# A change to a kernel

A Trainium2 kernel in raw Bass. Each change is traced through the code before it is run; then its result is given, and at the end why.

## The inputs

From the reference program:

~~~python
kernel_name = 'mk_seq_preln_d1_jaxref_r4_da95c1'
_drawn_inputs = setup_inputs
def setup_inputs(seed: int=0):
    np.random.seed(seed)
    _w = jnp.asarray
    def _L0_attn_setup():
        import jax, jax.numpy as jnp
        import numpy as np
        B, S, D = (4, 512, 256)
        key = jax.random.key(seed)
        k1, k2, k3, k4 = jax.random.split(key, 4)
        x = jax.random.normal(k1, (B, S, D), dtype=jnp.float32)
        Qw = jax.random.normal(k2, (D, D), dtype=jnp.float32) / 40
        Kw = jax.random.normal(k3, (D, D), dtype=jnp.float32) / 40
        Vw = jax.random.normal(k4, (D, D), dtype=jnp.float32) / 40
        return {'x': x, 'Qw': Qw, 'Kw': Kw, 'Vw': Vw}
    _L0_attn_in = _L0_attn_setup()
    def _L0_ffn_setup():
        import jax, jax.numpy as jnp
        import numpy as np
        D_IN, D_H, D_OUT = (256, 256, 256)
        D_MOE = 1024
        N_EXPERTS = 8
        TOP_K = 2
        key = jax.random.key(seed)
        ks = jax.random.split(key, 10)
        s = lambda d: 1.0 / np.sqrt(d)
        x = jax.random.normal(ks[0], (2, 512, D_IN), dtype=jnp.float32)
        W_in = jax.random.normal(ks[1], (D_IN, D_H), dtype=jnp.float32) * s(D_IN)
        b_in = jnp.zeros((D_H,), jnp.float32)
        W_gate = jax.random.normal(ks[2], (D_H, N_EXPERTS), dtype=jnp.float32) * s(D_H)
        b_gate = jnp.zeros((N_EXPERTS,), jnp.float32)
        W1 = jax.random.normal(ks[3], (N_EXPERTS, D_H, D_MOE), dtype=jnp.float32) * s(D_H)
        b1 = jnp.zeros((N_EXPERTS, D_MOE), jnp.float32)
        W2 = jax.random.normal(ks[4], (N_EXPERTS, D_MOE, D_H), dtype=jnp.float32) * s(D_MOE)
        b2 = jnp.zeros((N_EXPERTS, D_H), jnp.float32)
        W_out = jax.random.normal(ks[5], (D_H, D_OUT), dtype=jnp.float32) * s(D_H)
        b_out = jnp.zeros((D_OUT,), jnp.float32)
        return {'x': x, 'W_in': W_in, 'b_in': b_in, 'W_gate': W_gate, 'b_gate': b_gate, 'W1': W1, 'b1': b1, 'W2': W2, 'b2': b2, 'W_out': W_out, 'b_out': b_out}
    _L0_ffn_in = _L0_ffn_setup()
    _d = {'L0_attn_x': _L0_attn_in['x'], 'L0_attn_Qw': _L0_attn_in['Qw'], 'L0_attn_Kw': _L0_attn_in['Kw'], 'L0_attn_Vw': _L0_attn_in['Vw'], 'L0_ffn_W_in': _L0_ffn_in['W_in'], 'L0_ffn_b_in': _L0_ffn_in['b_in'], 'L0_ffn_W_gate': _L0_ffn_in['W_gate'], 'L0_ffn_b_gate': _L0_ffn_in['b_gate'], 'L0_ffn_W1': _L0_ffn_in['W1'], 'L0_ffn_b1': _L0_ffn_in['b1'], 'L0_ffn_W2': _L0_ffn_in['W2'], 'L0_ffn_b2': _L0_ffn_in['b2'], 'L0_ffn_W_out': _L0_ffn_in['W_out'], 'L0_ffn_b_out': _L0_ffn_in['b_out']}
    _x0 = _d['L0_attn_x']
    _d['L0_attn_x'] = jax.random.normal(jax.random.fold_in(jax.random.key(seed), 1), (1, 4096, 256), dtype=_x0.dtype)
    del _x0
    return _d
def setup_inputs(seed=0):
    import zlib
    import numpy as np
    out = dict(_drawn_inputs(seed))
    spreads = {'L0_ffn_b_in': (0.0, 0.1),
     'L0_ffn_b_gate': (0.0, 0.1),
     'L0_ffn_b1': (0.0, 0.1),
     'L0_ffn_b2': (0.0, 0.1),
     'L0_ffn_b_out': (0.0, 0.1)}
    factors = {}
    for name, (base, spread) in spreads.items():
        noise = np.random.default_rng([zlib.crc32(name.encode()), seed]).standard_normal(out[name].shape)
        drawn = base * np.exp(spread * noise) if base else spread * noise
        out[name] = jnp.asarray(drawn.astype(out[name].dtype))
    for name, factor in factors.items():
        out[name] = (out[name] * factor).astype(out[name].dtype)
    return out
~~~

## The kernel

This version passes the check below. Parts that the changes do not touch are left out, as marked.

~~~python
from contextlib import ExitStack
import concourse.bass as bass
from concourse import mybir
F32 = mybir.dt.float32
F32R = mybir.dt.float32r
BF16 = mybir.dt.bfloat16
I32 = mybir.dt.int32
U32 = mybir.dt.uint32
ALU = mybir.AluOpType
ACT = mybir.ActivationFunctionType
AX = mybir.AxisListType
P = 128
# ... lines 13 to 19 left out
    pe.matmul(out, w[0], m[1], start=False, stop=False)
    return pe.matmul(out, w[1], m[0], start=False, stop=stop)
# ... lines 22 to 29 stand in the diff
        [lambda h: ("ln2", h, 2)],
        [lambda h: ("fT", h)],
# ... lines 32 to 36 left out
    def ffn_group():
# ... lines 38 to 42 left out
                last_fT = out[0][1]
        if loads < NH and 2 * loads + 1 < fins and loads - 1 <= last_fT:
# ... lines 45 to 50 stand in the diff
        scores = [("qk", s, c) for c in range(nc_of(s))] if s < NT else []
        exps = []
        if 1 <= s <= NT:
            plan.append(("mx", s - 1))
            exps = [("ex", s - 1, c) for c in range(nc_of(s - 1))]
            plan += exps[:2]
            exps = exps[2:]
        if scores:
            plan.append(scores.pop(0))
        if last_pv:
            plan.append(last_pv)
            last_pv = None
        plan += [("fin", i) for i in finished]
# ... lines 64 to 66 left out
        if k < NH:
            ahead = [("xT", k)] if s % 2 == 0 else [("qm", k), ("v", k)]
        if k + 1 < NH:
            if s % 2 == 0:
                ahead = ahead + [("ln1", k + 1, 0)]
            else:
                ahead = [("ln1", k + 1, 1), ahead[0], ("ln1", k + 1, 2), ahead[1]]
# ... lines 74 to 78 left out
        for n, (j, c) in enumerate(slots):
            if scores:
                plan.append(scores.pop(0))
            plan.append(("tp", j, c))
            if exps:
                plan.append(exps.pop(0))
            if last_pv:
                plan.append(last_pv)
            last_pv = ("pv", j, c)
            upto = (n + 1) * len(ahead) // len(slots)
            plan += ahead[placed:upto] + ffn_group()
            placed = upto
# ... lines 91 to 96 stand in the diff
    S, D = x_in.shape[1], x_in.shape[2]
    E, F = W1.shape[0], W1.shape[2]
    K2 = 2
    NT = S // P
    NH = NT // 2
    DC = D // P
    CH = 4 * P
    NCH = S // CH
    HC = F // P
    TS = 2 * P
    REGION = S + TS
    NTILES = (K2 * S + E * (TS - 1)) // TS
    ROW = D + 1
    NOWHERE = 1.0e6
    SCALE = 1.0 / float(D) ** 0.5
    NS = 10
    GW = D + E
    assert D == 256 and E == 8 and F == 1024 and S % CH == 0
    x = x_in.rearrange("a s d -> (a s) d")
    y_out = out.rearrange("a s d -> (a s) d")
    xs = nc.dram_tensor("routed_rows", [E * REGION + TS, ROW], F32).ap()
    yk = nc.dram_tensor("expert_rows", [K2 * S, D], F32).ap()
    x2d = nc.dram_tensor("x_after_attention", [S, D], F32).ap()
    plan = make_plan(NT)
# ... lines 121 to 123 left out
    KINDS = ("wT", "M", "G", "xT", "qm", "v", "fT", "t", "pre")
    HILO = ("M", "xT", "qm", "v", "fT")
    job, hijob = {}, {}
    for it in plan:
        if it[0] in KINDS:
# ... lines 129 to 134 left out
    with ExitStack() as keep:
        def sbk(name, shape, dt):
            return keep.enter_context(nc.sbuf_tensor(name, shape, dt))
        def sem(name):
            return keep.enter_context(nc.semaphore(name))
        ident = sbk("ident", [P, P], F32)
        route_w = sbk("route_w", [P, NT, K2], F32)
        tile_row = sbk("tile_row", [1, NTILES], I32)
        tile_expert = sbk("tile_expert", [1, NTILES], I32)
        pad_row = sbk("pad_row", [1, E], I32)
        scores = sbk("scores", [P, NS, CH], F32)
        assert DC * F == HC * D == 4 * CH and NS >= 10
        w1r0 = scores[:, NS - 8:NS - 4, :].rearrange("p s n -> p (s n)").rearrange("p (c n) -> p c n", c=DC)
# ... lines 148 to 153 stand in the diff
            ps_s = [ctx.enter_context(nc.psum_tensor(f"ps_s{k}", [P, CH], F32)) for k in range(2)]
            ps_t = [ctx.enter_context(nc.psum_tensor(f"ps_t{k}", [P, CH], F32)) for k in range(2)]
            ps_o = [ctx.enter_context(nc.psum_tensor(f"ps_o{k}", [P, CH], F32)) for k in range(2)]
            ps_m = [ctx.enter_context(nc.psum_tensor(f"ps_m{k}", [P, CH], F32)) for k in range(2)]
            xT = [sb(f"xT{k}", [P, DC, S], F32R) for k in "hl"]
# ... lines 159 to 166 left out
            trow = sb("trow", [P, 2, K2, ROW], F32)
            Mw = [sb(f"Mw{k}", [P, DC, D], F32R) for k in "hl"]
            Vws = [sb(f"Vw{k}", [P, DC, D], F32R) for k in "hl"]
            Wi = [sb(f"Wi{k}", [P, DC, GW], F32R) for k in "hl"]
            pad = sb("pad", [P, ROW], F32)
            causal = sb("causal", [P, CH], F32)
            bin_row = sb("bin_row", [P, D], F32)
            bin_col = sb("bin_col", [P, DC], F32)
# ... lines 175 to 177 left out
            before = sb("before", [P, P], BF16)
            ones = sb("ones", [P, P], BF16)
            earlier = sb("earlier", [P, E, E], F32)
            target_i = sb("target_i", [P, NT, K2], I32)
            target = sb("target", [P, NT, K2], F32)
# ... lines 183 to 196 left out
            pick = [sb(f"pick{k}", [P, 2, E], F32) for k in range(K2)]
            prod = sb("prod", [P, K2, 2, E], F32)
            lk = sb("lk", [P, K2, 2], F32)
# ... lines 200 to 206 left out
            posf = sb("posf", [P, 2, K2], F32)
            slot = sb("slot", [P, NT, K2], U32)
            tabe = sb("tabe", [1, 4, E], F32)
            tabj = sb("tabj", [1, E, E], F32)
# ... lines 211 to 224 stand in the diff
            vchain = sem("vchain")
            pchain = sem("pchain")
            var_ready = [sem(f"var_ready{k}") for k in (1, 2)]
            log_done = [sem(f"log_done{k}") for k in (1, 2)]
            rstd_guess = [sem(f"rstd_guess{k}") for k in (1, 2)]
            ln_done = sem("ln_done")
# ... lines 231 to 236 stand in the diff
            scores_full = sem("scores_full")
            scores_out = sem("scores_out")
# ... lines 239 to 252 left out
            scattered = sem("scattered")
            tables = sem("tables")
# ... lines 255 to 261 stand in the diff
                    sp.dma_start(xn[h % 2][:], x[h * 2 * P:(h + 1) * 2 * P, :].rearrange(
# ... lines 263 to 269 stand in the diff
                for c in range(DC):
                    sp.dma_start(bin_col[:, c:c + 1],
                                 b_in[c * P:(c + 1) * P].rearrange("(p a) -> p a", a=1)).then_inc(w_in, 16)
                for h in range(1, 2):
                    load_x(h)
                for it in plan:
                    if it[0] == "xT" and it[1] + 2 < NH:
# ... lines 277 to 287 left out
                    elif it[0] == "ld2" and it[1] < NH - 1:
# ... lines 289 to 293 left out
                        sp.dma_start(xn2[:], x2d[h * 2 * P:(h + 1) * 2 * P, :].rearrange(
                            "(t p) d -> p t d", p=P)).then_inc(x2_ld, 16)
# ... lines 296 to 309 stand in the diff
            @block.gpsimd
            def _(pool):
# ... lines 312 to 316 left out
                link(pool.memset(ident[:], 0.0))
                pool.affine_select(out=ident[:], in_=ident[:], compare_op=ALU.not_equal, fill=1.0, base=0,
                                   pattern=[[-1, P]], channel_multiplier=1).then_inc(consts, 1)
                link(pool.memset(causal[:], 0.0))
                pool.affine_select(out=causal[:, CH - P:], in_=causal[:, CH - P:], compare_op=ALU.is_ge, fill=NEG,
                                   base=0, pattern=[[-1, P]], channel_multiplier=1).then_inc(consts, 1)
                link(pool.memset(before[:], 0.0))
                pool.affine_select(out=before[:], in_=before[:], compare_op=ALU.is_ge, fill=1.0, base=0,
                                   pattern=[[-1, P]], channel_multiplier=1).then_inc(consts, 1)
                pool.memset(ones[:], 1.0).then_inc(consts, 1)
                link(pool.memset(earlier[:], 0.0))
                pool.affine_select(out=earlier[:], in_=earlier[:], compare_op=ALU.is_ge, fill=1.0, base=0,
                                   pattern=[[-1, E], [1, E]], channel_multiplier=0).then_inc(consts, 1)
                pool.iota(target_i[:], pattern=[[2 * P, NT], [1, K2]], base=0,
                          channel_multiplier=2).then_inc(consts, 1)
                pool.iota(base_i[:], pattern=[[REGION, E]], base=0, channel_multiplier=0).then_inc(consts, 1)
                pool.iota(tau_i[:], pattern=[[1, NTILES]], base=0, channel_multiplier=0).then_inc(consts, 1)
                link(pool.memset(pad[:], 0.0))
                pool.memset(pad[:, D:ROW], NOWHERE).then_inc(consts, 1)
                for it in plan:
                    if it[0] == "route" and it[2] == 0:
# ... lines 338 to 341 left out
                        pool.wait_ge(wdone, 1)
                        pool.tensor_copy(trow[:, :, :, D], target[:, 2 * h:2 * h + 2, :]).then_inc(t_ready, 1)
                    elif it[0] == "place" and it[2] == 1:
# ... lines 345 to 347 left out
                        for s in range(2):
                            for k in range(K2):
                                pool.indirect_dma_start(
                                    xs, bass.IndirectOffsetOnAxis(ap=slot[:, 2 * h + s, k:k + 1], axis=0),
                                    trow[:, s, k, :], None, bounds_check=E * REGION - 1).then_inc(scattered, 16)
                pool.wait_ge(scattered, 16 * 2 * K2 * NH)
# ... lines 354 to 362 stand in the diff
                    src = ps_m[job[it] % 2][:, 0:w]
                    if len(dst.shape) == 3:
# ... lines 365 to 371 stand in the diff
                    elif it[0] == "qm":
                        hi(it, QT[it[1] % 2][0][:])
# ... lines 374 to 377 left out
                    elif it[0] == "ex":
                        _, i, c = it
# ... lines 380 to 382 left out
                        p = scores[:, g % NS, 0:w]
                        nc.scalar.activation(p, p, ACT.Exp, bias=negm[:, i:i + 1], scale=SCALE,
                                             accum_out=lsum[:, i, c:c + 1]).then_inc(exp_done, 1)
                    elif it[0] == "tp":
                        _, i, c = it
# ... lines 388 to 392 left out
                        nc.scalar.copy(PT[g % 2][0][:, 0:w], ps_t[g % 2][:, 0:w]).then_inc(pt_hi, 1)
                    elif it[0] in ("ln1", "ln2") and it[2] == 1:
# ... lines 395 to 398 left out
                        nc.scalar.activation(nw[k][:, 2, :], nw[k][:, 1, :], ACT.Exp,
                                             scale=-0.5).then_inc(rstd_guess[k], 1)
# ... lines 401 to 406 stand in the diff
                    n = job[it]
# ... lines 408 to 418 stand in the diff
                                at = ce * D + cd * P
                                last = pe.transpose(ps[:, at:at + P], wraw[it[1]][:, cd, ce * P:(ce + 1) * P],
                                                    ident[:])
                        last.then_inc(misc_full, 1)
                    elif kind == "M":
                        pe.wait_ge(misc_done, job[("wT", 1)] + 1)
                        ps = bank(it)
                        for cd in range(DC):
                            for ce in range(DC):
                                last = pe.matmul(ps[:, cd * D:(cd + 1) * D], wTr[0][:, ce, cd * P:(cd + 1) * P],
                                                 wTr[1][:, ce, :], start=(ce == 0), stop=(ce == DC - 1))
                        last.then_inc(misc_full, 1)
# ... lines 431 to 437 stand in the diff
                                last = pe.matmul(ps[:, cd * E:(cd + 1) * E], w, wg[:, ce, :],
                                                 start=(ce == 0), stop=(ce == DC - 1))
                        last.then_inc(misc_full, 1)
                    elif kind in ("xT", "fT"):
                        h = it[1]
                        if kind == "xT":
# ... lines 444 to 446 left out
                        src = xn[h % 2] if kind == "xT" else xn2
                        ps = bank(it)
                        for s in range(2):
                            for c in range(DC):
                                at = c * 2 * P + s * P
                                last = pe.transpose(ps[:, at:at + P], src[:, s, c * P:(c + 1) * P], ident[:])
                        last.then_inc(misc_full, 1)
                    elif kind == "qm":
                        h = it[1]
                        pe.wait_ge(misc_done, max(job[("xT", h)], job[("M", 0)]) + 1)
                        ps = bank(it)
                        for c2 in range(DC):
                            for c1 in range(DC):
                                last = mm3(pe, ps[:, c2 * D:(c2 + 1) * D],
                                           [m[:, c1, c2 * P:(c2 + 1) * P] for m in Mw],
                                           [t[:, c1, h * 2 * P:(h + 1) * 2 * P] for t in xT],
                                           c1 == 0, c1 == DC - 1)
# ... lines 464 to 470 stand in the diff
                                at = (2 * h + s) * P
                                last = mm3(pe, ps[:, s * D:(s + 1) * D], [t[:, c, at:at + P] for t in xT],
                                           [w[:, c, :] for w in Vws], c == 0, c == DC - 1)
                        last.then_inc(misc_full, 1)
# ... lines 475 to 481 stand in the diff
                                       [w[:, c, :] for w in Wi], c == 0, c == DC - 1)
                        last.then_inc(misc_full, 1)
                    elif kind == "pre":
                        h = it[1]
                        pe.wait_ge(sel_ready, h + 1)
                        ps = bank(it)
# ... lines 488 to 490 left out
                    elif kind == "qk":
                        _, i, c = it
                        g = chunk0[i] + c
                        w, wide = width(i, c)
                        if c == 0:
                            pe.wait_ge(misc_done, job[("qm", i // 2)] + 1)
# ... lines 497 to 499 left out
                        for d in range(DC):
                            last = mm3(pe, ps_s[g % 2][:, 0:wide], [q[:, d, at:at + P] for q in QT[i // 2 % 2]],
                                       [t[:, d, c * CH:c * CH + wide] for t in xT], d == 0, d == DC - 1)
                        last.then_inc(scores_full, 1)
                    elif kind == "tp":
                        _, i, c = it
# ... lines 506 to 510 left out
                        for k in range(w // P):
                            last = pe.transpose(ps_t[g % 2][:, k * P:(k + 1) * P],
                                                scores[:, g % NS, k * P:(k + 1) * P], ident[:])
                        last.then_inc(pt_full, 1)
                    elif kind == "pv":
                        _, i, c = it
# ... lines 517 to 529 left out
            def _(dve):
# ... lines 531 to 535 left out
                def layernorm(k, h, src, dst, ready, piece):
# ... lines 537 to 545 left out
                    elif piece == 2:
# ... lines 547 to 550 left out
                        for s in range(2):
                            last = dve.tensor_scalar(dst[:, s, :], src[s], mv[k][:, s, 0:1], y[:, s:s + 1],
                                                     ALU.subtract, ALU.mult)
                        last.then_inc(ready, 1)
                def lo(it, dst, hi_part):
                    dve.wait_ge(misc_hi, hijob[it] + 1)
                    src = ps_m[job[it] % 2][:, 0:dst.free_size()].rearrange("p (c n) -> p c n", c=dst.shape[1])
# ... lines 558 to 581 stand in the diff
                    elif kind == "M":
                        lo(it, Mw[1][:], Mw[0][:])
                    elif kind == "G":
# ... lines 585 to 587 left out
                        link(dve.tensor_copy(Wi[0][:, :, D:GW], g2))
                        dve.tensor_tensor(Wi[1][:, :, D:GW], g2, f32(Wi[0][:, :, D:GW]),
                                          ALU.subtract).then_inc(wdone, 1)
# ... lines 591 to 593 left out
                    elif kind == "ln1":
# ... lines 595 to 597 left out
                    elif kind == "ln2":
                        h = it[1]
                        if h < NH - 1:
# ... lines 601 to 608 left out
                    elif kind == "xT":
                        at = slice(it[1] * 2 * P, (it[1] + 1) * 2 * P)
                        lo(it, xT[1][:, :, at], xT[0][:, :, at])
                    elif kind == "qm":
# ... lines 613 to 619 left out
                    elif kind == "qk":
                        _, i, c = it
# ... lines 622 to 624 left out
                        if g >= NS:
                            dve.wait_ge(pt_full, g - NS + 1)
# ... lines 627 to 636 left out
                    elif kind == "tp":
                        _, i, c = it
# ... lines 639 to 641 left out
                        dve.tensor_tensor(PT[g % 2][1][:, 0:w], ps_t[g % 2][:, 0:w],
                                          f32(PT[g % 2][0][:, 0:w]), ALU.subtract).then_inc(pt_lo, 1)
# ... lines 644 to 653 left out
                    elif kind == "t":
                        _, h, s = it
                        if s == 0 and h >= 1:
                            dve.wait_ge(scattered, 16 * 2 * K2 * h)
# ... lines 658 to 671 left out
                    elif kind == "route" and it[2] == 1:
                        link(dve.tensor_reduce(rank[:], cmp[:, 0], AX.X, ALU.add))
                        dve.tensor_scalar(sel[:], rank[:], float(K2), None, ALU.is_lt).then_inc(sel_ready, 1)
# ... lines 675 to 677 left out
                    elif kind == "route":
# ... lines 679 to 682 left out
                        dve.tensor_tensor(gd[:], lk[:, 1, :], lk[:, 0, :], ALU.subtract).then_inc(gate_diff, 1)
                    elif kind == "pre":
# ... lines 685 to 691 left out
                        if it[1] == NH - 1:
                            dve.tensor_copy(pad_row[:], cnt[0:1, :]).then_inc(counted, 1)
# ... lines 694 to 731 left out
                dve.tensor_scalar(tile_row[:], part, float(E * REGION), None, ALU.min).then_inc(tables, 1)
# ... lines 733 to 741 left out
        with ExitStack() as ctx:
            def sb(name, shape, dt):
                return ctx.enter_context(nc.sbuf_tensor(name, shape, dt))
# ... lines 745 to 747 left out
            ps_e = [[ctx.enter_context(nc.psum_tensor(f"ps_e{p}{s}", [P, CH], F32)) for s in range(2)]
# ... lines 749 to 792 left out
            def _(sp):
                def load(t, p, head):
                    r = sp.snap(sp.value_load(tile_row[0:1, bass.ds(t, 1)], min_val=0, max_val=E * REGION))
                    e = sp.snap(sp.value_load(tile_expert[0:1, bass.ds(t, 1)], min_val=0, max_val=E - 1))
                    if not head:
                        done = sp.snap(t - 1)
                        q1 = sp.snap(DC * (t - 1))
                        q2 = sp.snap(HQ * (t - 1))
                        sp.wait_ge(xt_full, done)
                        sp.wait_ge(idx_done, done)
                    sp.dma_start(xr[p][:], xs[bass.ds(r, TS), :].rearrange("(a q) d -> q a d", q=P))\
                      .then_inc(in_x[p], 16)
                    if not head:
                        sp.wait_ge(w1_lo, q1)
                    sp.dma_start(w1r[p], W1[bass.ds(e, 1), :, :].rearrange("a (c q) n -> q (a c) n", q=P))\
                      .then_inc(in_w1[p], 16)
                    if not head:
                        sp.wait_ge(w2_lo, q2)
                    sp.dma_start(w2r[p], W2[bass.ds(e, 1), :, :].rearrange("a (q c) n -> q (a c) n", c=HC))\
                      .then_inc(in_w2[p], 16)
                    if not head:
                        sp.wait_ge(e_out, done)
                    sp.dma_start(b1s[p][:], b1[bass.ds(e, 1), :].rearrange("a (q c) -> q (a c)", c=HC))\
                      .then_inc(in_b[p], 16)
                    sp.dma_start(b2s[p][:], b2[bass.ds(e, 1), :].partition_broadcast(P).rearrange(
                        "q a n -> q (a n)")).then_inc(in_b[p], 16)
                sp.dma_start(xr[0][:], xs[0:TS, :].rearrange("(a q) d -> q a d", q=P)).then_inc(in_x[0], 16)
# ... lines 820 to 829 left out
            def _(pool):
                def store(t, p, head):
# ... lines 832 to 837 left out
                    for s in range(2):
                        pool.indirect_dma_start(
                            yk, bass.IndirectOffsetOnAxis(ap=eidx[p][:, s:s + 1], axis=0), esb[p][:, s, :], None,
                            bounds_check=K2 * S - 1, oob_is_err=False).then_inc(e_stored[p], 16)
# ... lines 842 to 846 left out
            def _(act):
# ... lines 848 to 852 left out
                def split_w2(t, p, q):
                    if q == 0:
                        act.wait_ge(in_w2[p], 16 * (half(t) + 1))
                    nc.scalar.copy(w2[p][0][:, 2 * q:2 * q + 2, :], w2r[p][:, 2 * q:2 * q + 2, :]).then_inc(w2_hi, 1)
                def rows_hi(t):
                    act.wait_ge(xt_full, t + 1)
                    nc.scalar.copy(xrT[0][:], ps_x[:].rearrange("q (c n) -> q c n", c=DC)).then_inc(xt_hi, 1)
# ... lines 860 to 887 left out
                nc.scalar.copy(wo[0][:], wor[:]).then_inc(wo_hi, 1)
            @block.tensor
            def _(pe):
                def rows(t, p, head):
# ... lines 892 to 894 left out
                    for s in range(2):
                        for c in range(DC):
                            at = c * TS + s * P
                            last = pe.transpose(ps_x[:, at:at + P], xr[p][:, s, c * P:(c + 1) * P], ident[:])
                    last.then_inc(xt_full, 1)
                def tile(t, p, first, head, last_tile):
                    for q in range(HQ):
# ... lines 902 to 908 left out
                        for k in range(2):
                            h = 2 * q + k
                            for c in range(DC):
                                last = mm3(pe, ps_h[q % 2][:, k * TS:(k + 1) * TS], [w[:, c, h, :] for w in w1[p]],
# ... lines 913 to 916 left out
                    for q in range(HQ):
# ... lines 918 to 922 left out
                        for h in (2 * q, 2 * q + 1):
                            for s in range(2):
# ... lines 925 to 930 stand in the diff
                n = (NTILES - 3) // 2
                with pe.Fori(0, n) as j:
# ... lines 933 to 937 left out
            def _(dve):
                def split_w1(t, p, c):
                    dve.wait_ge(w1_hi, DC * t + (c + 1))
                    dve.tensor_tensor(w1[p][1][:, c].rearrange("q h m -> q m h"),
                                      w1r[p][:, c, :].rearrange("q (m h) -> q m h", h=HC),
                                      f32(w1[p][0][:, c]).rearrange("q h m -> q m h"),
                                      ALU.subtract).then_inc(w1_lo, 1)
                def split_w2(t, p, q):
                    dve.wait_ge(w2_hi, HQ * t + (q + 1))
                    at = slice(2 * q, 2 * q + 2)
                    dve.tensor_tensor(w2[p][1][:, at, :], w2r[p][:, at, :], f32(w2[p][0][:, at, :]),
                                      ALU.subtract).then_inc(w2_lo, 1)
                def rows_lo(t):
                    dve.wait_ge(xt_hi, t + 1)
                    dve.tensor_tensor(xrT[1][:], ps_x[:].rearrange("q (c n) -> q c n", c=DC), f32(xrT[0][:]),
                                      ALU.subtract).then_inc(xt_lo, 1)
                def tile(t, p, head, last):
                    for q in range(HQ):
# ... lines 956 to 959 left out
                        dve.tensor_tensor(midT[1][:, at, :], mid[:, at, :], f32(midT[0][:, at, :]),
                                          ALU.subtract).then_inc(mid_lo, 1)
# ... lines 962 to 986 left out
        with ExitStack() as ctx:
            def sb(name, shape, dt):
                return ctx.enter_context(nc.sbuf_tensor(name, shape, dt))
            NB, NR = 6, 3
            ps_c = [ctx.enter_context(nc.psum_tensor(f"ps_c{k}", [P, CH], F32)) for k in range(NR)]
            ps_y = [ctx.enter_context(nc.psum_tensor(f"ps_y{k}", [P, CH], F32)) for k in range(NR)]
            yt = [sb(f"yt{p}", [P, 2, K2, D], F32) for p in range(NB)]
            part = [sb(f"part{p}", [P, 2, D], F32) for p in range(NR)]
            moe = [sb(f"moe{p}", [P, 2, D], F32) for p in range(NR)]
            moeT = [[sb(f"moeT{p}{k}", [P, DC, 2, P], F32R) for k in "hl"] for p in range(NR)]
            res = [sb(f"res{p}", [P, 2, D], F32) for p in range(NR)]
            f32 = lambda ap: ap.bitcast(F32)
            wo_lo = sem("wo_lo")
            y_in = [sem(f"y_in{p}") for p in range(NB)]
            part_done = sem("part_done")
            moe_done = sem("moe_done")
# ... lines 1003 to 1007 left out
            res_done = sem("res_done")
            stored = [sem(f"stored{p}") for p in range(NR)]
            block = ctx.enter_context(nc.Block())
            def rows_of(dram, h):
# ... lines 1012 to 1026 stand in the diff
            def _(pool):
                pool.wait_ge(wo_in, 32)
                pool.wait_ge(xall_in, 16 * (NT // XG))
                for h in range(NH):
                    xt = xall[:, 2 * h:2 * h + 2, :]
                    pool.tensor_tensor(xt, xt,
                                       bo[:].unsqueeze(1).to_broadcast([P, 2, D]), ALU.add).then_inc(xb_done, 1)
            @block.scalar
            def _(act):
                def weigh(h):
                    act.wait_ge(y_in[h % NB], 16 * (h // NB + 1))
                    if h >= NR:
                        act.wait_ge(moe_done, h - NR + 1)
                    for t in range(2):
                        last = nc.scalar.activation(part[h % NR][:, t, :], yt[h % NB][:, t, 0, :], ACT.Copy,
# ... lines 1042 to 1045 left out
                for h in range(NH):
                    if h + 2 < NH:
                        weigh(h + 2)
                    act.wait_ge(mt_full, h + 1)
                    if h >= NR:
                        act.wait_ge(y_full, h - NR + 1)
                    nc.scalar.copy(moeT[h % NR][0][:].rearrange("p c t m -> p (c t m)"),
# ... lines 1053 to 1058 stand in the diff
                        if h >= NR:
                            pe.wait_ge(mt_lo, h - NR + 1)
                        for c in range(DC):
                            for t in range(2):
                                at = (c * 2 + t) * P
                                last = pe.transpose(ps_c[h % NR][:, at:at + P], moe[h % NR][:, t, c * P:(c + 1) * P],
                                                    ident[:])
                        last.then_inc(mt_full, 1)
                    if h >= 1:
# ... lines 1068 to 1071 left out
                        if k >= NR:
                            pe.wait_ge(res_done, k - NR + 1)
                        for t in range(2):
                            for c in range(DC):
                                last = mm3(pe, ps_y[k % NR][:, t * D:(t + 1) * D],
                                           [m[:, c, t, :] for m in moeT[k % NR]],
# ... lines 1078 to 1080 left out
            def _(dve):
                def weigh(h):
                    b = h % NB
                    if h >= NR:
                        dve.wait_ge(mt_full, h - NR + 1)
                    dve.wait_ge(part_done, h + 1)
                    for t in range(2):
                        last = dve.scalar_tensor_tensor(moe[h % NR][:, t, :], yt[b][:, t, 1, :],
                                                        route_w[:, 2 * h + t, 1:2], part[h % NR][:, t, :],
                                                        ALU.mult, ALU.add)
                    last.then_inc(moe_done, 1)
                dve.wait_ge(wo_hi, 1)
                dve.tensor_tensor(wo[1][:], wor[:], f32(wo[0][:]), ALU.subtract).then_inc(wo_lo, 1)
                weigh(0)
                for h in range(NH + 1):
                    if h + 1 < NH:
                        weigh(h + 1)
                    if h < NH:
                        dve.wait_ge(mt_hi, h + 1)
                        dve.tensor_tensor(moeT[h % NR][1][:].rearrange("p c t m -> p (c t m)"), ps_c[h % NR][:],
                                          f32(moeT[h % NR][0][:]).rearrange("p c t m -> p (c t m)"),
                                          ALU.subtract).then_inc(mt_lo, 1)
                    if h >= 1:
# ... lines 1104 to 1106 left out
                        if k >= NR:
                            dve.wait_ge(stored[k % NR], 16 * (k // NR))
                        dve.tensor_tensor(res[k % NR][:].rearrange("p t d -> p (t d)"), ps_y[k % NR][:],
                                          xall[:, 2 * k:2 * k + 2, :].rearrange("p t d -> p (t d)"),
                                          ALU.add).then_inc(res_done, 1)
# ... lines 1112 to 1125 left out
    for i, (shape, dtype) in enumerate(_OUTS):
# ... lines 1127 to 1132 left out
~~~

## The check

Each version is built for the chip and then run in the instruction-level simulator with its race detector on. The run must end, and the outputs must be finite and agree with the reference within bounds. A version can fail by a data race, a semaphore race, a deadlock, NaN or inf, wrong values, a read of memory that it has not written, or a refusal by the build. The simulator fills memory that was never written with NaN and refuses most reads of bytes that still belong to an earlier tile. The race detector takes semaphore waits and drains, with what follows from them, as order. Queue order serves between TensorE's matmuls and transposes, except in the row-tile case below; on another engine it does not order a compute instruction's write after an earlier compute instruction's read, whatever the distance. It also counts as data races, when nothing orders them, two engines on one PSUM bank and 32-partition quadrant, reads included; two matmuls from different row tiles of one tiling mode into one bank and quadrant; and two Pool instructions in which different Q7 cores both read or both write the same 16 partitions, the cores being counted from each operand's start partition. A wait on an engine's compute instruction covers its earlier compute instructions. Most reads of SBUF or PSUM bytes last written under another tensor's name are refused, padding included.

## Change 1, to the kernel above

~~~diff
--- before.py
+++ after.py
@@ -22,8 +22,8 @@
 def make_plan(NT):
     NH = NT // 2
     nc_of = lambda i: i // 4 + 1
-    plan = [("wT", 0), ("ln1", 0, 0), ("wT", 1), ("ln1", 0, 1), ("wT", 2), ("ln1", 0, 2), ("M", 0), ("xT", 0),
-            ("G", 0), ("qm", 0), ("v", 0)] + [("ln1", 1, k) for k in range(3)]
+    plan = [("wT", 0), ("ln1", 0, 0), ("ln1", 0, 1), ("wT", 1), ("ln1", 0, 2), ("M", 0), ("xT", 0), ("Vw", 0),
+            ("ln1", 1, 0), ("ln1", 1, 1), ("qm", 0), ("ln1", 1, 2), ("v", 0)]
     groups = [[g(h) for g in group] for h in range(NH) for group in (
         [lambda h: ("ln2", h, 0)],
         [lambda h: ("ln2", h, 1)],
@@ -45,6 +45,7 @@
             out = out + [("ld2", loads)]
             loads += 1
         return out
+    late = [("Wi", 0), ("wT", 2), ("G", 0)]
     next_b, last_pv, finished = 0, None, []
     s = 0
     while next_b < NT or groups or finished:
@@ -91,6 +92,8 @@
         plan += ahead[placed:] + scores + exps
         if not slots:
             plan += ffn_group()
+        plan += late[:1]
+        late = late[1:]
         s += 1
     return plan
 def build_kernel(nc, x_in, Qw, Kw, Vw, W_in, b_in, W_gate, b_gate, W1, b1, W2, b2, W_out, b_out, out):
@@ -148,6 +151,9 @@
         w2r0 = scores[:, NS - 4:NS, :].rearrange("p s n -> p (s n)").rearrange("p (c n) -> p c n", c=HC)
         in_w1 = [sem(f"in_w1{p}") for p in range(2)]
         in_w2 = [sem(f"in_w2{p}") for p in range(2)]
+        def keep_warm(pe, bank, n):
+            for _ in range(n):
+                pe.matmul(bank[:, 0:P], ident[:], ident[:], start=True, stop=True)
         with ExitStack() as ctx:
             def sb(name, shape, dt):
                 return ctx.enter_context(nc.sbuf_tensor(name, shape, dt))
@@ -211,14 +217,15 @@
             base255 = sb("base255", [P, E], F32)
             tabi = sb("tabi", [1, E], I32)
             f32 = lambda ap: ap.bitcast(F32)
-            wraw = [scores[:, k, :].rearrange("p (c n) -> p c n", c=DC) for k in range(4)]
-            wTr = [scores[:, 4 + k, :].rearrange("p (c n) -> p c n", c=DC) for k in range(3)]
-            bin_wide = scores[:, 7, 0:DC * P].rearrange("p (c n) -> p c n", c=DC)
+            wraw = [scores[:, NS - 1 - k, :].rearrange("p (c n) -> p c n", c=DC) for k in (3, 2, 0, 4)]
+            wTr = [scores[:, NS - 1 - k, :].rearrange("p (c n) -> p c n", c=DC) for k in (5, 6, 1)]
+            bin_wide = scores[:, NS - 3, 0:DC * P].rearrange("p (c n) -> p c n", c=DC)
             flat = scores[0:1, :, :].rearrange("p s n -> p (s n)")
             oneh = flat[:, 0:2 * NTILES * E].rearrange("p (k t e) -> p k t e", k=2, e=E)
             tabf = flat[:, 2 * NTILES * E:2 * NTILES * E + 4 * NTILES].rearrange("p (k t) -> p k t", k=4)
             assert 2 * NTILES * E + 4 * NTILES <= (NS - 8) * CH
             w_in = sem("w_in")
+            attn_w_in = sem("attn_w_in")
             x_ld = [sem(f"x_ld{p}") for p in range(2)]
             res_ld = [sem(f"res_ld{p}") for p in range(2)]
             consts = sem("consts")
@@ -231,6 +238,7 @@
             ln2_done = sem("ln2_done")
             wcast = sem("wcast")
             wdone = sem("wdone")
+            vw_lo = sem("vw_lo")
             misc_full = sem("misc_full")
             misc_hi = sem("misc_hi")
             misc_done = sem("misc_done")
@@ -255,7 +263,11 @@
             counted = sem("counted")
             padded = sem("padded")
             block = ctx.enter_context(nc.Block())
-            N_W = 9
+            N_W = 6
+            pad2 = pad[:].unsqueeze(1).to_broadcast([P, 2, ROW])
+            def padding(eng, e):
+                r = eng.snap(eng.value_load(pad_row[0:1, e:e + 1], min_val=0, max_val=E * REGION - TS))
+                eng.dma_start(xs[bass.ds(r, TS), :].rearrange("(p a) d -> p a d", a=2), pad2).then_inc(padded, 16)
             @block.sync
             def _(sp):
                 def load_x(h):
@@ -263,7 +275,8 @@
                         "(t p) d -> p t d", p=P)).then_inc(x_ld[h % 2], 16)
                 load_x(0)
                 for k, w in enumerate((Qw, Kw, W_in, Vw)):
-                    sp.dma_start(wraw[k], w.rearrange("(c p) n -> p c n", p=P)).then_inc(w_in, 16)
+                    sp.dma_start(wraw[k], w.rearrange("(c p) n -> p c n", p=P)).then_inc(
+                        w_in if k == 2 else attn_w_in, 16)
                 sp.dma_start(wg[:], W_gate.rearrange("(c p) n -> p c n", p=P)).then_inc(w_in, 16)
                 sp.dma_start(bin_row[:], rows_bcast(b_in, P)).then_inc(w_in, 16)
                 sp.dma_start(bgate[:], rows_bcast(b_gate, P)).then_inc(w_in, 16)
@@ -296,14 +309,11 @@
                 sp.wait_ge(pt_full, chunk0[NT])
                 sp.dma_start(w1r0, W1[0].rearrange("(c p) n -> p c n", p=P)).then_inc(in_w1[0], 16)
                 sp.dma_start(w2r0, W2[0].rearrange("(p c) n -> p c n", c=HC)).then_inc(in_w2[0], 16)
-                pad2 = pad[:].unsqueeze(1).to_broadcast([P, 2, ROW])
                 sp.dma_start(xs[E * REGION:E * REGION + TS, :].rearrange("(p a) d -> p a d", a=2),
                              pad2).then_inc(padded, 16)
                 sp.wait_ge(counted, 1)
-                for e in range(E):
-                    r = sp.snap(sp.value_load(pad_row[0:1, e:e + 1], min_val=0, max_val=E * REGION - TS))
-                    sp.dma_start(xs[bass.ds(r, TS), :].rearrange("(p a) d -> p a d", a=2),
-                                 pad2).then_inc(padded, 16)
+                for e in range(E // 2):
+                    padding(sp, e)
                 for p in range(2):
                     sp.wait_ge(x2_stored[p], 16 * NH)
                 sp.wait_ge(padded, 16 * (E + 1))
@@ -354,9 +364,6 @@
             @block.scalar
             def _(act):
                 act.preload_act_table_set("natural_log_exp_and_others")
-                act.wait_ge(w_in, 16 * N_W)
-                nc.scalar.copy(Vws[0][:], wraw[3]).then_inc(wcast, 1)
-                nc.scalar.copy(Wi[0][:, :, 0:D], wraw[2]).then_inc(wcast, 1)
                 def hi(it, dst):
                     act.wait_ge(misc_full, job[it] + 1)
                     w = dst.free_size()
@@ -365,7 +372,13 @@
                         src = src.rearrange("p (c n) -> p c n", c=dst.shape[1])
                     nc.scalar.copy(dst, src).then_inc(misc_hi, 1)
                 for it in plan:
-                    if it[0] == "M":
+                    if it[0] == "Vw":
+                        act.wait_ge(attn_w_in, 16 * 3)
+                        nc.scalar.copy(Vws[0][:], wraw[3]).then_inc(wcast, 1)
+                    elif it[0] == "Wi":
+                        act.wait_ge(w_in, 16 * N_W)
+                        nc.scalar.copy(Wi[0][:, :, 0:D], wraw[2]).then_inc(wcast, 1)
+                    elif it[0] == "M":
                         hi(it, Mw[0][:])
                     elif it[0] == "xT":
                         hi(it, xT[0][:, :, it[1] * 2 * P:(it[1] + 1) * 2 * P])
@@ -401,6 +414,9 @@
                     elif it[0] == "route" and it[2] == 2:
                         act.wait_ge(gate_diff, it[1] + 1)
                         nc.scalar.activation(ge[:], gd[:], ACT.Exp).then_inc(gate_exp, 1)
+                act.wait_ge(counted, 1)
+                for e in range(E // 2, E):
+                    padding(nc.scalar, e)
             @block.tensor
             def _(pe):
                 def bank(it):
@@ -408,11 +424,16 @@
                     if n >= 2:
                         pe.wait_ge(misc_done, n - 1)
                     return ps_m[n % 2]
-                pe.wait_ge(w_in, 16 * N_W)
+                pe.wait_ge(consts, 1)
+                keep_warm(pe, ps_o[0], 16)
                 pe.wait_ge(consts, 9)
                 for it in plan:
                     kind = it[0]
                     if kind == "wT":
+                        if it[1] == 0:
+                            pe.wait_ge(attn_w_in, 16 * 3)
+                        elif it[1] == 2:
+                            pe.wait_ge(w_in, 16 * N_W)
                         ps = bank(it)
                         for ce in range(DC):
                             for cd in range(DC):
@@ -431,7 +452,7 @@
                     elif kind == "G":
                         pe.wait_ge(misc_done, job[("wT", 2)] + 1)
                         ps = bank(it)
-                        pe.wait_ge(wdone, 2)
+                        pe.wait_ge(wdone, 3)
                         for cd in range(DC + 1):
                             for ce in range(DC):
                                 w = wTr[2][:, ce, cd * P:(cd + 1) * P] if cd < DC else bin_wide[:, ce, :]
@@ -464,7 +485,7 @@
                         last.then_inc(misc_full, 1)
                     elif kind == "v":
                         h = it[1]
-                        pe.wait_ge(wdone, 4)
+                        pe.wait_ge(vw_lo, 1)
                         ps = bank(it)
                         for s in range(2):
                             for c in range(DC):
@@ -475,7 +496,7 @@
                     elif kind == "t":
                         _, h, s = it
                         pe.wait_ge(misc_done, job[("fT", h)] + 1)
-                        pe.wait_ge(wdone, 6)
+                        pe.wait_ge(wdone, 5)
                         ps = bank(it)
                         for c in range(DC):
                             last = mm3(pe, ps[:, 0:GW], [t[:, c, s * P:(s + 1) * P] for t in x2T],
@@ -558,24 +579,25 @@
                     dve.tensor_tensor(dst, src, f32(hi_part), ALU.subtract).then_inc(misc_done, 1)
                 dve.wait_ge(consts, 9)
                 dve.tensor_copy(target[:], target_i[:]).then_inc(wdone, 1)
-                dve.wait_ge(w_in, 16 * N_W)
-                last = None
-                for c in range(DC):
-                    last = dve.tensor_copy(bin_wide[:, c, :], bin_col[:, c:c + 1].to_broadcast([P, P]))
-                last.then_inc(wdone, 1)
                 dve.tensor_copy(tau[:], tau_i[:])
                 dve.tensor_scalar(base255[:], base_i[:], -float(TS - 1), None, ALU.add)
                 dve.tensor_copy(base[:], base_i[:]).then_inc(wdone, 1)
-                dve.wait_ge(wdone, 3)
+                dve.wait_ge(wdone, 2)
                 link(dve.tensor_copy(cnt[:], base[:]))
-                dve.wait_ge(wcast, 1)
-                dve.tensor_tensor(Vws[1][:], wraw[3], f32(Vws[0][:]), ALU.subtract).then_inc(wdone, 1)
-                dve.wait_ge(wcast, 2)
-                dve.tensor_tensor(Wi[1][:, :, 0:D], wraw[2], f32(Wi[0][:, :, 0:D]),
-                                  ALU.subtract).then_inc(wdone, 1)
                 for it in plan:
                     kind = it[0]
-                    if kind == "wT":
+                    if kind == "Vw":
+                        dve.wait_ge(wcast, 1)
+                        dve.tensor_tensor(Vws[1][:], wraw[3], f32(Vws[0][:]), ALU.subtract).then_inc(vw_lo, 1)
+                    elif kind == "Wi":
+                        dve.wait_ge(w_in, 16 * N_W)
+                        for c in range(DC):
+                            last = dve.tensor_copy(bin_wide[:, c, :], bin_col[:, c:c + 1].to_broadcast([P, P]))
+                        last.then_inc(wdone, 1)
+                        dve.wait_ge(wcast, 2)
+                        dve.tensor_tensor(Wi[1][:, :, 0:D], wraw[2], f32(Wi[0][:, :, 0:D]),
+                                          ALU.subtract).then_inc(wdone, 1)
+                    elif kind == "wT":
                         dve.wait_ge(misc_full, job[it] + 1)
                         dve.tensor_copy(wTr[it[1]], ps_m[job[it] % 2][:].rearrange("p (c n) -> p c n", c=DC))\
                            .then_inc(misc_done, 1)
@@ -925,6 +947,7 @@
                                 last = mm3(pe, ps_e[p][s][:, 0:D], [m[:, h, s * P:(s + 1) * P] for m in midT],
                                            [w[:, h, :] for w in w2[p]], h == 0, h == HC - 1)
                     last.then_inc(e_full, 1)
+                keep_warm(pe, ps_e[0][0], 24)
                 rows(0, 0, True)
                 tile(0, 0, True, True, False)
                 tile(1, 1, False, True, False)
@@ -1012,15 +1035,19 @@
                 return dram[h * 2 * P:(h + 1) * 2 * P, :].rearrange("(t p) d -> p t d", p=P)
             @block.sync
             def _(sp):
-                for h in range(NH + NB):
+                def load(h):
                     if h >= NB:
-                        k = h - NB
-                        sp.wait_ge(res_done, k + 1)
-                        sp.dma_start(rows_of(y_out, k), res[k % NR][:]).then_inc(stored[k % NR], 16)
-                    if h < NH:
-                        sp.dma_start(yt[h % NB][:].rearrange("p t k d -> p t (k d)"),
-                                     yk[h * 4 * P:(h + 1) * 4 * P, :].rearrange(
-                                         "(t p k) d -> p t (k d)", p=P, k=K2)).then_inc(y_in[h % NB], 16)
+                        sp.wait_ge(moe_done, h - NB + 1)
+                    sp.dma_start(yt[h % NB][:].rearrange("p t k d -> p t (k d)"),
+                                 yk[h * 4 * P:(h + 1) * 4 * P, :].rearrange(
+                                     "(t p k) d -> p t (k d)", p=P, k=K2)).then_inc(y_in[h % NB], 16)
+                for h in range(NB):
+                    load(h)
+                for k in range(NH):
+                    if k + NB < NH + 2 and k >= 2:
+                        load(k + NB - 2)
+                    sp.wait_ge(res_done, k + 1)
+                    sp.dma_start(rows_of(y_out, k), res[k % NR][:]).then_inc(stored[k % NR], 16)
                 for p in range(NR):
                     sp.wait_ge(stored[p], 16 * ((NH - p + NR - 1) // NR))
             @block.gpsimd
@@ -1053,6 +1080,7 @@
                                    ps_c[h % NR][:]).then_inc(mt_hi, 1)
             @block.tensor
             def _(pe):
+                keep_warm(pe, ps_c[0], 24)
                 for h in range(NH + 1):
                     if h < NH:
                         pe.wait_ge(moe_done, h + 1)
~~~

### Trace

**Step 1. Hunks in order.**
- `make_plan` start list: new order, items `("Vw", 0)` added, `wT 2` and `G` removed.
- `late = [("Wi", 0), ("wT", 2), ("G", 0)]`, one appended at the end of each `s` trip.
- `keep_warm`: n fp32 matmuls of `ident` into a given bank.
- `wraw`, `wTr`, `bin_wide`: new slots of `scores`. New semaphore `attn_w_in`.
- New semaphore `vw_lo`.
- `N_W` 9 to 6; `pad2` hoisted; helper `padding`.
- SP weight loads split over `w_in` and `attn_w_in`.
- SP pads 4 experts instead of 8.
- Act: `Vw` and `Wi` become plan items; Act pads experts 4..7 at its end.
- PE: warm-up on `ps_o[0]`; waits moved; `wdone` thresholds 2→3 and 6→5; `v` waits on `vw_lo`.
- DVE: `bin_wide`, the `Vws` low part and the `Wi` low part become plan items.
- Expert phase: warm-up on `ps_e[0][0]`. Last phase: SP loop rewritten, warm-up on `ps_c[0]`.

**Step 2. Slots.** With NS = 10, `wraw` uses slots 6, 7, 9, 5 (Qw, Kw, W_in, Vw). `wTr` uses 4, 3, 8. `bin_wide` uses slot 7. All are distinct except that `bin_wide` shares slot 7 with Kw. Does its write meet the Kw read? Kw is read only by PE at `wT 1`. DVE at `wT 1` does `dve.wait_ge(misc_full, job[it] + 1)`, and it writes `bin_wide` later, at `Wi`. The Kw DMA was waited for by PE, so it is ordered too.

**Step 3. Score chunks against late weights.** Chunk g lands in slot g % 10. Since `nc_of(i) = i // 4 + 1`, trips s = 0..3 bring g = 0, 1, 2, 3, trip 4 brings 4 and 5, trip 5 brings 6 and 7, trip 6 brings 8 and 9. `Wi` ends trip 0, `wT 2` ends trip 1, `G` ends trip 2. By then slots 0..2 are in use; the live late data sit in 7, 8 and 9. Slots 3 and 4 are read by `M`, and slot 5 by `Vw`, both in the start list.

Queue order does not protect a DVE write after a DVE read, so each needs a semaphore. Vw in slot 5: the DVE read increments `vw_lo`, PE's `v` waits on it and increments `misc_full`, and DVE sees that through `misc_hi` or `misc_full` before g = 5. W_in in slot 9: the DVE read precedes DVE's `wT 2` copy, whose `misc_done` PE waits for in `G` by `pe.wait_ge(misc_done, job[("wT", 2)] + 1)`. That `G` comes back through its job count before g = 9. Act's reads are covered by `wcast` 1 and 2. PE's `G` read of slots 7 and 8 is before DVE evacuates that bank. All of these are ordered.

**Step 4. DMA counts.** On `w_in`: W_in, wg, bin_row, bgate and two bin_col make 6, matching `N_W = 6`. On `attn_w_in`: Qw, Kw, Vw make 3, matching `16 * 3`. Each wait asks for the full total, so partial increments of several DMAs cannot satisfy it. DVE reads `bin_col` after its own `w_in` wait, and reads Vw after `wcast` 1, which follows Act's wait.

**Step 5. `wdone`.** DVE increments in order: target 1, base 2, bin_wide 3, Wi low 4, G 5. `cnt` copies `base` after `wait_ge(wdone, 2)`. PE `G` needs bin_wide: 3. PE `t` needs G: 5. Pool needs target: 1. `v` now uses `vw_lo`. The counts agree. The left-out lines around DVE's `G` are not printed.

**Step 6. Can `t` come before `G` in the plan?** That would deadlock PE at `wdone >= 5`. A `ld2 0` needs `2 * loads + 1 < fins`, so tiles 0 and 1 must be finished. `ex 1` appears only in trip 2, so `tp 1` is there at the earliest. Its `pv` is held in `last_pv` until the next slot or trip, hence trip 3. `G` ends trip 2. So `t` follows `G`, and `late` empties in three trips.

**Step 7. Job numbering.** `job` is built from the plan by `KINDS`, with `wT` and `G` included and `Vw` and `Wi` not. PE, Act and DVE walk the same plan, so banks and counts follow the new order. `M` still follows `wT 0` and `wT 1`, and `qm` follows `M` and `xT 0`. `Vw` on Act waits only for DMAs, and on DVE only for Act. At `Wi` DVE waits for `wcast` 2, given by Act at the same plan place. No circle appears.

**Step 8. Layernorm pieces.** `ln1 0 0` and `ln1 0 1` are now adjacent. The old plan ran all three pieces of `ln1 1` adjacent, and the `wT 1` once between pieces made PE wait on nothing of DVE's, so it gave no ordering. For `ln1 1 0` overwriting `mv` after `ln1 0 2` read it: `xT 0` is in between, PE transposes `xn[0]` only when it is ready, and DVE's `lo` waits `misc_hi`. That gives a semaphore path. The piece bodies are partly left out.

**Step 9. Warm-ups.** PE waits `consts >= 1`. Pool's first `consts` increment is the `affine_select` on `ident`, and the nine printed increments account for the total of 9. The operand is fp32 [128,128] and the output is 512 bytes in one bank. `ps_o[0]`, `ps_e[0][0]` and `ps_c[0]` are next written by PE itself, and readers wait on those later results. The later groups open with start or are transposes; the `h == 0` start clears the bits the warm-up set, as the Trainium skill's PSUM page describes. `ident` lives in `keep`, so it is still valid under its name.

**Step 10. Padding on two queues.** 1 + 4 + 4 = 9 DMAs meet `16 * (E + 1)`, a full total on SP. `counted` is incremented by the instruction that writes `pad_row`; both queues wait on it. `pad` is written by Pool, covered by DVE's `consts` wait. Each block lies inside its own expert region of S + TS rows, so the two queues do not overlap. Plain DMAs from Act are HWDGE, which the Trainium skill's DMA page allows. Act reaches this after its whole plan; SP waits only at its end, and DVE's `counted` comes from the last `pre`, needing nothing of Act's tail.

**Step 11. Last-phase SP loop.** NH = 16, NB = 6. First loads are 0..5. For k = 2, `load(6)` waits `moe_done >= 1`; k = 7 gives `load(11)` waiting 6; k = 11 gives `load(15)` waiting 10; k = 12 fails `18 < 18`. All 16 load once. Is the old `yt` free? Act reads half 0 and DVE half 1; DVE waits `part_done` before incrementing `moe_done`, so both reads are covered.

Does the delay starve anything? `res_done` k + 1 comes in DVE trip k + 1, which needs Act's trip k + 1, and that starts with `weigh(k + 3)`. SP has loaded through k + 4 before that wait (k = 1: through 5, needing 4). No deadlock. Each `y_in` has one DMA in flight, because the previous count was waited for before its `moe_done`.

**Step 12. Weighing.** Nothing printed fails. The riskiest new access is the DVE chunk write into slots 7 to 9 after the late weights; `pe.wait_ge(misc_done, job[("wT", 2)] + 1)` with the `G` evacuation closes it. Residual doubt lies in left-out lines of `G` and layernorm. The forecast is that the version passes.

Verdict before the run: it passes the check (chance of passing: 85 in 100).

### Result

The version passed the check.

## Why change 1 passed

A near version failed with a data race:

~~~text
RaceCondition: Single-core race (core 0)
READ(scores) without proper synchronization with prior op WRITE(scores) which is DVE instruction #58, but this READ is only synchronized with DVE instructions through #55.
Prior Instruction I-6537 : DVE TENSOR_TENSOR_REDUCE_ADD_MAX wait:S[scores_full]>=3 out=[dt.float32@scores_set+1024:[[5120, 128], [1, 384]], dt.float32@mxs_set+16:[[256, 128], [1, 1]]] in=[dt.float32@ps_s0_set:[[512, 128], [1, 384]], dt.float32@causal_set+128:[[512, 128], [1, 384]], -300000000000000000000000000000000000000, 1] isa_opcode=174 verify=True op_name=TENSOR_TENSOR_REDUCE_ADD_MAX rd1_en=True subdim=0 shape=CustomDveShape.TTSS imm2=0.0 row=1 perf_max=0 stateful=False 
[cut]
~~~

From that version to this one:

~~~diff
--- before.py
+++ after.py
@@ -220,5 +220,5 @@
             wraw = [scores[:, NS - 1 - k, :].rearrange("p (c n) -> p c n", c=DC) for k in (3, 2, 0, 4)]
             wTr = [scores[:, NS - 1 - k, :].rearrange("p (c n) -> p c n", c=DC) for k in (5, 6, 1)]
-            bin_wide = scores[:, NS - 8, 0:DC * P].rearrange("p (c n) -> p c n", c=DC)
+            bin_wide = scores[:, NS - 3, 0:DC * P].rearrange("p (c n) -> p c n", c=DC)
             flat = scores[0:1, :, :].rearrange("p s n -> p (s n)")
             oneh = flat[:, 0:2 * NTILES * E].rearrange("p (k t e) -> p k t e", k=2, e=E)
~~~

The easiest break is a late preprocessing operand sitting in a `scores` slot that the attention chunks already use. The plan appends `("Wi", 0)`, `("wT", 2)` and `("G", 0)` after trips 0, 1 and 2, and trip s = 2 issues chunk g = 2 before `G`. This version puts `bin_wide` at `scores[:, NS - 3, ...]`, slot 7. Chunk 7 first appears in trip 5, and DVE's own evacuation of `G` lies before it.

The near version used `NS - 8`, slot 2. Its message names a DVE write at `scores_set+1024` (2 × 512), 384 wide, after `S[scores_full]>=3`: chunk g = 2. The message does not name the reader. It is likely PE's `G` matmul reading `bin_wide[:, ce, :]`, since PE's `wdone` wait reaches only DVE work before that chunk. By the plan order DVE overwrites the broadcast bias before `G` uses it, so waiting for the chunk write would give `G` scores instead of the bias (not run).

The deciding rule is from the code: the plan order and g % NS. The message shows that this access lacks the required synchronization.

On a chip. No chip run of this version is shown, and a pass in the simulator leaves that open.

The trace in hindsight. The forecast was right. Step 3 decided it: it placed slots 0..2 in use by the time `G` runs, and the live late data in slots 7, 8 and 9. The pass settles the doubt about layernorm ordering in step 8 and the unseen `G` lines in step 5, for the simulator only. Step 6 rested partly on left-out slot lines, step 7 on the left-out filling of `job`, and step 10 on the left-out computation of `pad_row`.

To carry over. When setup work moves into a pipelined loop and its operands share a ring buffer, list each operand's slot and its last read, and compare them with the trip in which the ring first writes that slot.
